# A change to a kernel

A Trainium2 kernel in raw Bass for eight cores. Each change is traced through the code before it is run; then its result is given, and at the end why.

## The inputs

From the reference program:

~~~python
kernel_name = 'mk_decoder_postln_d1_seqx_r4_a499a9'
~~~

The reference program's inputs, by name, type and shape, before any split over the cores:

~~~text
x: float32 [16, 256, 512]
ctx_2048: float32 [16, 256, 512]
L0_attn_Wqg: float32 [512, 3072]
L0_attn_Wkv: float32 [512, 3072]
L0_attn_Wo: float32 [2048, 512]
L0_attn_ls_iaw: float32 [16]
L0_attn_ls_hws: float32 [16]
L0_xattn_gamma: float32 []
L0_ffn_gate_up_packed: int32 [2816, 64]
L0_ffn_gate_up_scales: float16 [4, 2816]
L0_ffn_down_packed: int32 [512, 176]
L0_ffn_down_scales: float16 [11, 512]
~~~

## The kernel

This version passes the check below. Parts that the changes do not touch are left out, as marked.

~~~python
from contextlib import ExitStack
import numpy as np
import concourse.bass as bass
from concourse import mybir
P = 128
ALU = mybir.AluOpType
ACT = mybir.ActivationFunctionType
AXX = mybir.AxisListType.X
F32 = mybir.dt.float32
F16 = mybir.dt.float16
U16 = mybir.dt.uint16
I32 = mybir.dt.int32
# ... lines 13 to 45 left out
def attention_phase(nc, mem, xs, ident, ident16, x, w_qg, w_kv, w_o, ls_iaw, ls_hws, fw):
    B, T, D = x.shape
    H = ls_iaw.shape[0]
    DV = w_o.shape[0] // H
    DK = w_qg.shape[1] // H - DV
# ... lines 51 to 173 left out
    S = len(ORDER)
    OPENS = [all(g != k for g, _ in ORDER[:i]) for i, (k, _) in enumerate(ORDER)]
# ... lines 176 to 193 left out
    ALL_STAGES = [x for part in SPLITS for x in part]
    STAGE_NO = {x: n for n, x in enumerate(ALL_STAGES)}
    def stages_of(s, parts, of):
        all_ = SPLITS[s + 1] if s + 1 < len(SPLITS) else []
        return [(STAGE_NO[x], x) for i in parts
# ... lines 199 to 211 left out
    def sync(sp, asides):
        def load_x(b):
            sp.dma_start(xs[:, b], x[b].rearrange("(t p) d -> p t d", p=P)).then_inc(s_xin[b], 16)
        def load_weights(first, last):
            for n, (kind, i, kt, m) in list(enumerate(ALL_STAGES))[first:last]:
                if n >= FIRST:
                    sp.wait_ge(s_wlo, n - (FIRST if n < FIRST + STAGES else STAGES) + 1)
# ... lines 219 to 223 left out
                sp.dma_start(dst, src).then_inc(s_stage[slot_of(n)], 16)
# ... lines 225 to 227 left out
        sp.dma_start(ls[:, 0:H], ls_iaw.rearrange("(a h) -> a h", a=1)).then_inc(s_ls, 16)
        sp.dma_start(ls[:, H:2 * H], ls_hws.rearrange("(a h) -> a h", a=1)).then_inc(s_ls, 16)
        load_weights(4, FIRST)
        load_x(1)
        fw.load_scales(sp)
        at = FIRST
        for s, aside in enumerate(asides):
            last = min(sum(len(part) for part in SPLITS[:s + 1]) + STAGES - 1, len(ALL_STAGES))
# ... lines 236 to 239 left out
    def tensor(pe):
# ... lines 241 to 245 left out
        def project_first(kt):
            pe.wait_ge(s_wlo, STAGE_NO["w", 0, kt, 1] + 1)
            for kind in range(3):
                for t in range(TT):
                    if kt == 0 and kind == 0:
                        pe.wait_ge(s_xT, t + 1)
                    for n, (a, c) in enumerate(PASSES):
# ... lines 253 to 280 left out
        def transpose_qk(s, t, out):
# ... lines 282 to 289 left out
            for part in range(2):
                for c in range(QK // P):
                    j = part * (QK // P) + c
                    ins = nc.tensor.transpose(tr16[:, j * P:(j + 1) * P], qk_n[:, t, part, c * P:(c + 1) * P],
                                              ident16[:])
            ins.then_inc(s_tqk, 1)
        def scores(a, pair):
# ... lines 297 to 299 left out
            for jt in range(TT):
                for n, (kp, qp) in enumerate(PASSES):
                    for e in range(2):
                        rows = slice(e * DK, (e + 1) * DK)
                        ins = nc.tensor.matmul(sim[e][:, jt * T:(jt + 1) * T],
                                               qkT[rows, kp, 2 + pair, jt * P:(jt + 1) * P],
                                               qkT[rows, qp, pair, :], start=(n == 0), stop=(n == 2))
# ... lines 307 to 323 left out
        def transpose_o(u, t, attend, bank_used):
# ... lines 325 to 334 left out
            for part in range(2):
                for h in range(HG):
                    j = part * HG + h
                    ins = nc.tensor.transpose(tr16[:, j * P:(j + 1) * P], o_n[:, t, part, h * DV:(h + 1) * DV],
                                              ident16[:])
            ins.then_inc(s_tro, 1)
        def project_out(u, gap):
# ... lines 342 to 348 left out
            for t in range(TT):
                for h in range(HG):
                    for n, (op, wp) in enumerate(PASSES):
# ... lines 352 to 442 left out
    def scalar(act):
        def split_weights(s, parts, of=4):
            for n, (kind, i, kt, m) in stages_of(s, parts, of):
# ... lines 446 to 471 left out
        def attention(a, pair, gap=no_gap):
# ... lines 473 to 636 left out
    def vector(dve):
        def split_weights(s, parts, of=4):
            for n, (kind, i, kt, m) in stages_of(s, parts, of):
# ... lines 640 to 665 left out
        def norm(s, j):
            heads, t = (2 * HG if j < 2 else HG), j % 2
            dve.wait_ge(s_rno, 4 * s + j + 1)
            rows = raw[:, t, :]
            scale = rno[:, j, 0:heads].unsqueeze(2).broadcast_to([P, heads, 512 // heads])
            if j >= 2:
                rows = first[1][t][:] if s == 0 else rows
                nc.vector.tensor_tensor(v_n[:, s % 2, t, :].rearrange("p (h c) -> p h c", h=heads),
                                        rows.rearrange("p (h c) -> p h c", h=heads), scale, ALU.mult).then_inc(s_nat, 1)
                return
            nc.vector.tensor_tensor(rows.rearrange("p (h c) -> p h c", h=heads),
                                    rows.rearrange("p (h c) -> p h c", h=heads), scale, ALU.mult).then_inc(s_nrm, 1)
            dve.wait_ge(s_nrm, 2 * s + j + 1)
            nc.vector.tensor_copy(qk_n[:, t, HI, :], rows).then_inc(s_nhi, 1)
            dve.wait_ge(s_nhi, 2 * s + j + 1)
            nc.vector.tensor_tensor(qk_n[:, t, LO, :], rows, qk_n[:, t, HI, :], ALU.subtract).then_inc(s_nat, 1)
# ... lines 682 to 891 left out
    phase.S, phase.TT, phase.z_all = S, TT, TT * RESIDUALS[S]
# ... lines 893 to 895 left out
class FfnWeights:
# ... lines 897 to 902 left out
    def __init__(self, nc, mem, ident16, gate_up_packed, gate_up_scales, down_packed, down_scales):
        KT, HALF, words = gate_up_packed.shape
        J, _, down_words = down_packed.shape
        I, D = 2 * words, 4 * down_words
# ... lines 907 to 910 left out
        self.KT, self.J, self.I, self.D = KT, J, I, D
# ... lines 912 to 936 left out
    def load_scales(self, sp):
        sp.dma_start(self.gu_sc, self.gate_up_scales).then_inc(self.s_sld, 16)
    def load_gate_up(self, sp):
        for half in range(2):
            sp.dma_start(self.gu_pk[half * P // 2:(half + 1) * P // 2], self.gate_up_packed.rearrange("g b c -> b g c")
                         ).then_inc(self.s_gpk, 16)
    def load_down(self, sp):
        for half in range(2):
            sp.dma_start(self.dn_pk[half * P // 2:(half + 1) * P // 2], self.down_packed.rearrange("j b c -> b j c")
                         ).then_inc(self.s_dpk, 16)
        sp.dma_start(self.dn_scale, self.down_scales.rearrange("(a j) o -> a j o", a=1).broadcast_to([P, self.J, self.D])
                     ).then_inc(self.s_dsc, 16)
    def transpose_scales(self, pe, bank):
        pe.wait_ge(self.s_sld, 16)
        KT, J = self.KT, self.J
# ... lines 952 to 964 left out
    def make_shifts(self):
        for half in range(2):
            rows = slice(half * P // 2, (half + 1) * P // 2)
            for byte in range(2):
                ins = self.nc.vector.memset(self.to_low[rows, byte:byte + 1], 8 * byte + 4 * half)
        ins.then_inc(self.s_shift, 1)
    def digits(self, chunk):
        kind, a, b = self.CHUNKS[chunk]
        if kind == "gu":
            value = self.w_gu[:, b, a, :]
            return value, [(b, self.gu_words[:, a, :], value)]
        value = self.w_dn[:, HI, a:b, :]
        rows = value.rearrange("p j (e c) -> p j e c", e=2)
        return value.rearrange("p j o -> p (j o)"), [(e, self.dn_words[:, a:b, :], rows[:, :, e, :]) for e in range(2)]
    def decode(self, eng, chunk, stage):
        nc = self.nc
        value, parts = self.digits(chunk)
        size = value.shape[1]
        t = chunk - self.GU_CHUNKS
        if stage == self.DIGITS:
            if chunk == 0:
                eng.wait_ge(self.s_shift, 1)
                eng.wait_ge(self.s_gpk, 32)
            if t == 0:
                eng.wait_ge(self.s_dpk, 32)
            for byte, words, rows in parts:
                ins = nc.vector.tensor_scalar(rows.bitcast(U16), words, self.to_low[:, byte:byte + 1], 0xF,
                                              ALU.logical_shift_right, ALU.bitwise_and)
            ins.then_inc(self.s_raw, 1)
        elif stage == self.BITS:
            eng.wait_ge(self.s_raw, chunk + 1)
            nc.vector.tensor_scalar(value.bitcast(U16), value.bitcast(U16), 512.0, 28672.0, ALU.mult,
                                    ALU.add).then_inc(self.s_bits, 1)
        elif stage == self.VALUE:
            eng.wait_ge(self.s_bits, chunk + 1)
            nc.vector.tensor_scalar(value.bitcast(U16), value.bitcast(U16), 0x8E00, None,
                                    ALU.bitwise_and).then_inc(self.s_val, 1)
        elif stage == self.SCALE:
            _, a, b = self.CHUNKS[chunk]
            eng.wait_ge(self.s_val, chunk + 1)
            if t == 0:
                eng.wait_ge(self.s_dsc, 16)
            after(eng, self.s_dlo, t - 1)
            nc.vector.scalar_tensor_tensor(out=self.dn_prod[:, t % 2, 0:size], in0=value, scalar=self.DS,
                                           in1=self.dn_scale[:, a:b, :].rearrange("p j o -> p (j o)"), op0=ALU.mult,
                                           op1=ALU.mult).then_inc(self.s_prod, 1)
        elif stage == self.HIGH:
            eng.wait_ge(self.s_prod, t + 1)
            nc.scalar.activation(value, self.dn_prod[:, t % 2, 0:size], ACT.Copy).then_inc(self.s_dhi, 1)
        else:
            _, a, b = self.CHUNKS[chunk]
            eng.wait_ge(self.s_dhi, t + 1)
            nc.gpsimd.tensor_tensor(self.w_dn[:, LO, a:b, :].rearrange("p j o -> p (j o)"),
                                    self.dn_prod[:, t % 2, 0:size], value, ALU.subtract).then_inc(self.s_dlo, 1)
def cross_phase(nc, mem, xs, ident, fw, before, ctx_in, gamma):
    UNITS, _, L = ctx_in.shape
    DQ = 32
    HU = P // DQ
    LT = L // P
    HALF = P // 2
    KS = 3 * DQ
    SCALE = float(DQ) ** -0.5
    LN_EPS = 1e-5
    SLOTS = HU * LT
    T_AT = 13
    W_AT = T_AT + 4
    LTS = 2
    TILES = HU * LTS
    W_RING = 2 * LTS
    PAIR = 2 * LT
    TT = xs.shape[2]
    assert L == 512 and UNITS == 4
    def sb(name, shape, dt=F32):
        return mem.sb("c_" + name, shape, dt)
    def sem(name):
        return mem.sem("c_" + name)
    def sems(name, count=2):
        return [sem(f"{name}{u}") for u in range(count)]
    def loaded(sems, u):
        return sems[u % 2], 16 * (u // 2 + 1)
    cx = mem.view("ctx", [P, 2, L])
    c_parts = mem.view("ctx", [P, 2, 2, L], F16, at=4096)
    x_parts = [mem.view("scores", [P, 2, 2, L], F16, at=12288)] * 2 + [mem.view("x_parts", [P, 2, 2, L], F16)] * 2
    val = mem.view("x_parts", [P, L], at=4096)
    wsum = mem.view("x_parts", [P, L], at=6144)
    attn = mem.view("x_parts", [P, L])
    wide = mem.view("x_parts", [P, LT, HU, DQ], at=2048)
    wide_flat = mem.view("x_parts", [P, LT, P], at=2048)
    stk_x = [mem.view("raw", [P, HU, L], F16), mem.view("qk", [P, HU, L], F16),
# ... lines 1054 to 1060 stand in the diff
    w_hi = mem.view("v", [P, W_RING, L], F16)
    w_lo = mem.view("v", [P, W_RING, L], F16, at=4096)
    wgt = mem.view("scores", [P, 2, LT, L])
    mx = sb("mx", [P, 2, SLOTS])
    m16 = sb("m16", [PAIR, 2, P], F16)
    pick = sb("pick", [P, HU])
    inverse = sb("inverse", [P, LT, HU])
    small = sb("small", [P, 13])
    neg_half, gam, vre, rst = (small[:, i:i + 1] for i in range(4))
    held = small[:, 4:5]
    mv, st6 = small[:, 5:7], small[:, 7:13]
    score, scoreT, pv = mem.banks[0:2], mem.banks[2:4], mem.banks[4:6]
    inv, tr = mem.banks[6], mem.banks[7]
    positions = inv[:, 0:LT * HU].rearrange("p (l h) -> p l h", l=LT)
    tiles = tr[:].rearrange("p (l h d) -> p l h d", l=LT, h=HU)
    s_gam = sem("gamma_loaded")
# ... lines 1077 to 1083 stand in the diff
    s_ctr, s_vT, s_vlo = sem("ctx_transposed"), sem("values_copied"), sem("values_ready")
    s_wlo, s_wd = sem("weights_split"), sem("tile_weighed")
    s_sc, s_mx, s_mtr, s_m16 = (sem(n) for n in ("scores_ready", "maxima_ready", "maxima_transposed", "maxima_rounded"))
    s_scT, s_exp = sem("scoresT_ready"), sem("weights_ready")
    s_pv, s_vc = sem("values_summed"), sem("value_sums_copied")
    s_wsp, s_ri, s_inv = sem("weight_sums_picked"), sem("weight_sums_inverted"), sem("inverses_spread")
    s_wide, s_on = sem("inverses_widened"), sem("attention_ready")
    s_z, s_st, s_mv = sem("residual_added"), sem("row_stats"), sem("row_moments")
    s_vre, s_rst, s_x2 = sem("variance_guarded"), sem("row_rsqrt"), sem("x2_ready")
    ROUNDED_BY_VECTOR = 4
    s_whi = sem("weights_high")
    def has(u):
        return 0 <= u < UNITS
    END_AT = dict(copy0=26, copy1=32, pick=35, invert=35, widen=36, spread=37, attention=39, residual=40,
                  stats=41, moments=42, guard=42, rsqrt=42, norm=45)
    def unit_and(s, i, lag):
        return divmod(SLOTS * s + i - lag, SLOTS)
    def ending(s, i, what):
        u, at = unit_and(s, i, END_AT[what])
        return u if at == 0 and has(u) else None
    def rows_at(s, i, lag):
        u, at = unit_and(s, i, lag)
        return (u, at // PAIR) if at % PAIR == 0 and has(u) else None
    TRANSPOSED, ROUNDED = PAIR + 1, PAIR + 2
    def x_unit(u):
        return xs[:, u // TT, u % TT, :]
    def weights_at(s, i):
        return unit_and(s, i, T_AT)
    def sums_at(s, i):
        return unit_and(s, i, W_AT)
    ON_VECTOR, ON_SCALAR, ON_GPSIMD = range(3)
    DECODE_AT = [{}, {}, {}]
    ENGINE = {fw.HIGH: ON_SCALAR, fw.LOW: ON_GPSIMD}
    for chunk, at in enumerate(DECODE_SLOTS, EARLY_CHUNKS):
        for stage, slot in enumerate(at):
            DECODE_AT[ENGINE.get(stage, ON_VECTOR)].setdefault(slot, []).append((chunk, stage))
    def decode_at(engine, eng, s, i):
        for chunk, stage in DECODE_AT[engine].get(SLOTS * s + i, ()):
            fw.decode(eng, chunk, stage)
    def sync(sp):
        def load_gamma():
            sp.dma_start(gam[:], gamma.rearrange("(p c) -> p c", c=1).broadcast_to([P, 1])).then_inc(s_gam, 16)
        def load_ctx(u):
            if u >= 2:
                sp.wait_ge(s_clo, u - 1)
# ... lines 1129 to 1139 stand in the diff
            if u == 1:
                sp.wait_ge(before.s_tqk, before.TT * before.S)
            stack(u, x_parts[u], s_xhi, s_xlo, stk_x[u], X_ROWS, s_stkx)
        def maxima_row(u, pair):
            sp.wait_ge(s_m16, 2 * u + pair + 1)
            sp.dma_start(stk_x[u][KS:KS + 1, 2 * pair:2 * pair + 2, :].rearrange("o h (a q) -> o (h a) q", q=P),
                         m16[:, pair, :]).then_inc(s_mrow[pair], 16)
        return load_gamma, load_ctx, stack_ctx, stack_x, maxima_row
    def tensor(pe):
        def transpose_ctx(u):
            pe.wait_ge(*loaded(s_cin, u))
            for lt in range(LT):
                at = slice(lt * P, (lt + 1) * P)
                ins = nc.tensor.transpose(tr[:, at], cx[:, u % 2, at], ident[:])
# ... lines 1154 to 1162 stand in the diff
            nc.tensor.matmul(score[j % 2][:], stk_x[u][0:KS, h, qt * P:(qt + 1) * P], stk_c[0:KS, u, h, :],
                             start=True, stop=True).then_inc(s_sc, 1)
        def transpose_maxima(u, pair):
            pe.wait_ge(s_mx, SLOTS * u + PAIR * (pair + 1))
            if u == 0 and pair == 0:
                pe.wait_ge(before.s_ags, 2 * before.S)
            after(pe, s_m16, 2 * u + pair)
            after(pe, s_on, u - 1)
            nc.tensor.transpose(inv[0:PAIR, 0:P], mx[:, u % 2, PAIR * pair:PAIR * (pair + 1)],
                                ident[:]).then_inc(s_mtr, 1)
        def scores_T(u, j):
            h, lt = divmod(j, LT)
            if j % PAIR == 0:
                pe.wait_ge(s_mrow[j // PAIR], 16 * (u + 1))
            if j == 0:
                if u == 0:
                    pe.wait_ge(s_cst, 2)
                    pe.wait_ge(before.s_ags, 2 * before.S)
            after(pe, s_exp, SLOTS * u + j - 1)
            nc.tensor.matmul(scoreT[j % 2][:], stk_c[0:KS + 1, u, h, lt * P:(lt + 1) * P],
                             stk_x[u][0:KS + 1, h, :], start=True, stop=True).then_inc(s_scT, 1)
        def weigh(u, j):
            h, lt = divmod(j, LT)
            first, last = j % PAIR == 0, j % PAIR == PAIR - 1
            if j == 0:
                pe.wait_ge(s_vlo, u + 1)
                if u == 0:
                    pe.wait_ge(before.s_z, before.z_all)
            if first:
                after(pe, s_vc, 2 * (u - 1) + h // 2 + 1)
            bank = pv[h // 2]
            if lt < LTS:
                n = h * LTS + lt
                pe.wait_ge(s_wlo, TILES * u + n + 1)
                hi, lo = w_hi[:, n % W_RING, :], w_lo[:, n % W_RING, :]
                nc.tensor.matmul(bank[:], vT_hi[:, u, lt, h, :], hi, start=first, stop=False)
                nc.tensor.matmul(bank[:], vT_hi[:, u, lt, h, :], lo, start=False, stop=False)
                nc.tensor.matmul(bank[h * DQ:(h + 1) * DQ, :], vT_lo[:, u, lt, h, :], hi, start=False,
                                 stop=False).then_inc(s_wd, 1)
            else:
                pe.wait_ge(s_exp, SLOTS * u + j + 1)
                ins = nc.tensor.matmul(bank[:], vT[:, u, lt - LTS, h, :], wgt[:, h % 2, lt, :], start=first, stop=last)
                ins.then_inc(s_pv if last else s_wd, 1)
        def step(s, slots):
            for i in slots:
                if has(s):
                    scores(s, i)
                t, w = weights_at(s, i), sums_at(s, i)
                if has(t[0]):
                    scores_T(*t)
                if has(w[0]):
                    weigh(*w)
                row = rows_at(s, i, TRANSPOSED)
                if row:
                    transpose_maxima(*row)
                u = ending(s, i, "pick")
                if u is not None:
                    if u == 0:
                        pe.wait_ge(s_pk, 2)
                    pe.wait_ge(s_vc, 2 * (u + 1))
                    after(pe, s_on, u)
                    pe.wait_ge(s_m16, 2 * min(u + 2, UNITS))
                    for lt in range(LT):
                        ins = nc.tensor.matmul(positions[:, lt, :], wsum[:, lt * P:(lt + 1) * P], pick[:], start=True,
                                               stop=True)
                    ins.then_inc(s_wsp, 1)
                u = ending(s, i, "spread")
                if u is not None:
                    pe.wait_ge(s_wide, u + 1)
                    for lt in range(LT):
                        ins = nc.tensor.matmul(inv[:, lt * P:(lt + 1) * P],
                                               wide_flat[:, lt, :], ident[:], start=True, stop=True)
                    ins.then_inc(s_inv, 1)
        return transpose_ctx, step
    def scalar(act):
# ... lines 1238 to 1249 stand in the diff
            if u == 0:
                act.wait_ge(s_cst, 2)
            for h in range(HU):
                at = slice(h * DQ, (h + 1) * DQ)
                nc.scalar.activation(vT_hi[:, u, :, h, at], tiles[:, 0:LTS, h, :], ACT.Copy)
                ins = nc.scalar.activation(vT[:, u, :, h, at], tiles[:, LTS:, h, :], ACT.Copy)
            ins.then_inc(s_vT, 1)
        def exponential(u, j):
            h, lt = divmod(j, LT)
            if j % PAIR == PAIR - 1:
# ... lines 1260 to 1265 stand in the diff
                if u < ROUNDED_BY_VECTOR:
                    nc.scalar.activation(w_hi[:, n % W_RING, :], scoreT[j % 2][:], ACT.Exp, scale=SCALE)
            nc.scalar.activation(wgt[:, h % 2, lt, :], scoreT[j % 2][:], ACT.Exp, scale=SCALE).then_inc(s_exp, 1)
        def step(s, slots):
            for i in slots:
                t = weights_at(s, i)
                if has(t[0]):
                    exponential(*t)
                row = rows_at(s, i, ROUNDED)
                if row:
                    u, pair = row
                    after(act, s_mrow[pair], 16 * u)
                    act.wait_ge(s_mtr, 2 * u + pair + 1)
                    nc.scalar.activation(m16[:, pair, :], inv[0:PAIR, 0:P], ACT.Copy).then_inc(s_m16, 1)
                if SLOTS * s + i in X_AT:
                    x_high(UNITS - TT + X_AT.index(SLOTS * s + i))
                for pair in range(2):
                    u = ending(s, i, f"copy{pair}")
                    if u is not None:
                        act.wait_ge(s_pv, 2 * u + pair + 1)
                        after(act, s_on, u)
                        after(act, s_wsp, u)
                        mine = slice(pair * HALF, (pair + 1) * HALF)
                        others = slice((1 - pair) * HALF, (2 - pair) * HALF)
                        nc.scalar.activation(val[mine, :], pv[pair][mine, :], ACT.Copy)
                        nc.scalar.activation(wsum[others, :], pv[pair][others, :], ACT.Copy).then_inc(s_vc, 1)
                u = ending(s, i, "widen")
                if u is not None:
# ... lines 1294 to 1300 stand in the diff
        return ctx_high, x_high, copy_values, step
    def gpsimd(pool):
        for h in range(HU):
            for q in range(HU):
                if q != h:
                    for v in (vT, vT_hi):
                        nc.gpsimd.memset(v[:, :, :, h, q * DQ:(q + 1) * DQ], 1.0 if q == (h + HU // 2) % HU else 0.0)
        nc.gpsimd.memset(neg_half[:], -0.5).then_inc(s_cst, 1)
        pool.wait_ge(s_cst, 1)
        nc.gpsimd.memset(stk_c[KS:KS + 1, :, :, :], 1.0).then_inc(s_cst, 1)
        pool.wait_ge(s_cst, 2)
        nc.gpsimd.memset(pick[:], 0.0).then_inc(s_pkz, 1)
        pool.wait_ge(s_pkz, 1)
        for n, base in enumerate((HALF, -HALF)):
            if n:
                pool.wait_ge(s_pk, n)
            nc.gpsimd.affine_select(out=pick[:], in_=pick[:], compare_op=ALU.not_equal, fill=1.0, base=base,
                                    pattern=[[-DQ, HU]], channel_multiplier=1).then_inc(s_pk, 1)
        def ctx_low(u):
            pool.wait_ge(s_chi, u + 1)
            nc.gpsimd.tensor_tensor(c_parts[:, u % 2, LO, :], cx[:, u % 2, :], c_parts[:, u % 2, HI, :],
                                    ALU.subtract).then_inc(s_clo, 1)
        def x_low(u):
            pool.wait_ge(s_xhi, u + 1)
            nc.gpsimd.tensor_tensor(x_parts[u][:, u % 2, LO, :], x_unit(u), x_parts[u][:, u % 2, HI, :],
                                    ALU.subtract).then_inc(s_xlo, 1)
        def weights_low(u, j):
            h, lt = divmod(j, LT)
            n = h * LTS + lt
            pool.wait_ge(s_exp, SLOTS * u + j + 1)
            if u >= ROUNDED_BY_VECTOR:
                pool.wait_ge(s_whi, HU * LTS * (u - ROUNDED_BY_VECTOR) + n + 1)
            nc.gpsimd.tensor_tensor(w_lo[:, n % W_RING, :], wgt[:, h % 2, lt, :], w_hi[:, n % W_RING, :],
                                    ALU.subtract).then_inc(s_wlo, 1)
        def step(s, slots):
            for i in slots:
                u, j = weights_at(s, i)
                if has(u) and j % LT < LTS:
                    weights_low(u, j)
                if SLOTS * s + i in X_AT:
                    x_low(UNITS - TT + X_AT.index(SLOTS * s + i))
                u = ending(s, i, "rsqrt")
                if u is not None:
                    pool.wait_ge(s_vre, u + 1)
                    nc.gpsimd.tensor_tensor(rst[:], vre[:], neg_half[:], ALU.pow).then_inc(s_rst, 1)
                decode_at(ON_GPSIMD, pool, s, i)
        return ctx_low, x_low, step
    def vector(dve):
        def values_low(u):
            dve.wait_ge(s_vT, u + 1)
            for h in range(HU):
                ins = nc.vector.tensor_tensor(vT_lo[:, u, :, h, :], tiles[:, 0:LTS, h, :],
                                              vT_hi[:, u, :, h, h * DQ:(h + 1) * DQ], ALU.subtract)
            ins.then_inc(s_vlo, 1)
        def maximum(u, j):
            if j == 0:
                after(dve, s_mtr, 2 * (u - 1))
            dve.wait_ge(s_sc, SLOTS * u + j + 1)
            nc.vector.tensor_reduce(mx[:, u % 2, j:j + 1], score[j % 2][:], AXX, ALU.max,
                                    negate=True).then_inc(s_mx, 1)
        def weights_high(u, j):
            h, lt = divmod(j, LT)
            dve.wait_ge(s_exp, SLOTS * u + j + 1)
            nc.vector.tensor_copy(w_hi[:, (h * LTS + lt) % W_RING, :], wgt[:, h % 2, lt, :]).then_inc(s_whi, 1)
        def end_unit(f, what):
            x = x_unit(f)
            if what == "invert":
                dve.wait_ge(s_wsp, f + 1)
                after(dve, s_wide, f)
                nc.vector.reciprocal(inverse[:], positions).then_inc(s_ri, 1)
            elif what == "attention":
                dve.wait_ge(s_inv, f + 1)
                nc.vector.tensor_tensor(attn[:], val[:], inv[:], ALU.mult).then_inc(s_on, 1)
            elif what == "residual":
                if f == 0:
                    dve.wait_ge(s_gam, 16)
                dve.wait_ge(s_on, f + 1)
                nc.vector.scalar_tensor_tensor(out=x, in0=attn[:], scalar=gam[:, 0:1], in1=x, op0=ALU.mult,
                                               op1=ALU.add).then_inc(s_z, 1)
            elif what == "stats":
# ... lines 1381 to 1392 left out
        def step(s, slots):
            for i in slots:
# ... lines 1395 to 1397 left out
                if has(u) and u >= ROUNDED_BY_VECTOR and j % LT < LTS:
# ... lines 1399 to 1405 left out
    phase.SLOTS, phase.UNITS = SLOTS, UNITS
    phase.EXPS_END = SLOTS * UNITS + T_AT
    phase.ALL = SLOTS * (UNITS - 1) + END_AT["norm"] + 1
# ... lines 1409 to 1411 left out
def ffn_phase(nc, mem, xs, ident, fw, before, out):
    B, TT_B, D = xs.shape[1:]
    TT = B * TT_B
    TB = TT_B * P
    J, KT = fw.J, fw.KT
# ... lines 1417 to 1430 left out
    part = [mem.view("wo", [P, 2, 2, TB], at=2 * J * D), mem.view("stage", [P, 2, 2, TB], at=2 * 4 * fw.CHUNK)]
# ... lines 1432 to 1460 left out
    DOWN_IN_SLOTS = {g: [(n, t) for t in range(TT_B)] for n, g in enumerate(DOWN_SLOTS)}
# ... lines 1462 to 1467 left out
    downs = {x: n + 1 for n, x in enumerate(DOWN)}
# ... lines 1469 to 1471 left out
    def unit_at(g):
        return [u for u, at in enumerate(TRANSPOSE_AT) if at == g]
    def sync(sp):
        for t in range(TT):
            sp.wait_ge(s_out, t + 1)
            sp.dma_start(out.rearrange("(t p) d -> t p d", p=P)[t], z[:, t, :]).then_inc(s_sto, 16)
        sp.wait_ge(s_sto, 16 * TT)
    def tensor(pe):
# ... lines 1480 to 1486 left out
        def group_sums(n, p):
            b, j = divmod(n, J)
            h, m = p // 2, PAIRS * n + p
            if n == 0 and p == 0:
                pe.wait_ge(fw.s_val, fw.GU_CHUNKS)
                pe.wait_ge(before.s_mx, before.SLOTS * before.UNITS)
# ... lines 1493 to 1495 left out
            if m == WIDE + 2:
                pe.wait_ge(before.s_exp, before.SLOTS * before.UNITS)
            elif m == BLOCK + 2:
                pe.wait_ge(before.s_on, before.UNITS)
# ... lines 1500 to 1510 left out
        def down(n, t):
# ... lines 1512 to 1515 left out
            for c, (hp, wp) in enumerate(PASSES):
# ... lines 1517 to 1519 left out
        def slot(g):
# ... lines 1521 to 1527 left out
            if g == DOWN_SLOTS[0]:
                pe.wait_ge(fw.s_val, len(fw.CHUNKS))
                pe.wait_ge(fw.s_dlo, fw.DN_CHUNKS)
                pe.wait_ge(before.s_vc, 2 * before.UNITS)
# ... lines 1532 to 1542 left out
    def scalar(act):
# ... lines 1544 to 1547 left out
        def scale_even(n, p):
# ... lines 1549 to 1552 left out
            nc.scalar.activation(part[n % 2][:, h, p % 2, :], z_bank(m)[:, 0:TB], ACT.Copy,
# ... lines 1554 to 1596 left out
    def gpsimd(pool):
        def add_halves(n, h):
# ... lines 1599 to 1601 left out
            nc.gpsimd.tensor_tensor(gu[:, n % GU, h, :], part[n % 2][:, h, 0, :], part[n % 2][:, h, 1, :],
# ... lines 1603 to 1615 left out
        def slot(g):
            for h, lag in enumerate(ADD_LAGS):
# ... lines 1618 to 1639 left out
    def vector(dve):
# ... lines 1641 to 1646 left out
        def scale_odd(n, p):
# ... lines 1648 to 1651 left out
            half = part[n % 2][:, h, p % 2, :]
# ... lines 1653 to 1732 left out
def decoder_layer(nc, x, ctx, w_qg, w_kv, w_o, ls_iaw, ls_hws, gamma, gate_up_packed, gate_up_scales, down_packed,
                  down_scales, out):
    B, T, D = x.shape
    TT = T // P
    UNITS = B * TT
    with ExitStack() as stack:
# ... lines 1739 to 1746 left out
        S = attention.S
# ... lines 1748 to 1767 left out
        def _(sp):
            load_gamma, load_ctx, stack_ctx, stack_x, maxima_row = cross.sync(sp)
            asides = [lambda: (load_ctx(0), load_ctx(1)), load_gamma, lambda: stack_ctx(0),
                      lambda: (load_ctx(2), stack_ctx(1)), lambda: load_ctx(3), lambda: stack_ctx(2), lambda: stack_ctx(3)]
            attention.sync(sp, asides)
            sp.wait_ge(attention.s_wlo, attention.stages)
            fw.load_gate_up(sp)
# ... lines 1775 to 1782 left out
            sp.wait_ge(attention.s_x1, UNITS)
            fw.load_down(sp)
            for u in range(2, UNITS):
                maxima_row(u, 0)
                maxima_row(u, 1)
            ffn.sync(sp)
        @block.tensor
        def _(pe):
            attend, attend_last = attention.tensor(pe)
            transpose_ctx, step = cross.tensor(pe)
            for s in range(S):
                u = s - CTX_AT
                if 0 <= u < UNITS:
# ... lines 1796 to 1803 left out
        def _(act):
            attend, attend_last = attention.scalar(act)
            ctx_high, x_high, copy_values, step = cross.scalar(act)
            for s in range(S):
                u = s - CTX_AT
                if 0 <= u < UNITS:
# ... lines 1810 to 1833 left out
        def _(dve):
# ... lines 1835 to 1837 left out
            for s in range(S):
                u = s - CTX_AT
                if 0 <= u < UNITS:
# ... lines 1841 to 1847 left out
NCORES = 8
# ... lines 1849 to 1859 left out
def byte_order(packed):
    rows, words = packed.shape
    places = P // 2
    groups = 4 * words // places
    a = packed.view(np.uint8).reshape(2, rows // 2, groups, places)
    return np.ascontiguousarray(a.transpose(2, 3, 1, 0)).reshape(groups, places, rows).view(packed.dtype)
def kernel(x, ctx_2048, L0_attn_Wqg, L0_attn_Wkv, L0_attn_Wo, L0_attn_ls_iaw, L0_attn_ls_hws, L0_xattn_gamma,
# ... lines 1867 to 1881 left out
    rows = x.shape[0] // NCORES
    nc = bacc.Bacc("TRN2", target_bir_lowering=False, num_devices=1)
    build_program(nc, (rows,) + x.shape[1:], weights)
    maps = [{"in_x": x[c * rows:(c + 1) * rows], "in_ctx": ctx[c * rows:(c + 1) * rows],
# ... lines 1886 to 1888 left out
~~~

## The check

Each version is built for the chip and then run in the instruction-level simulator with its race detector on. The run must end, and the outputs must be finite and agree with the reference within bounds. A version can fail by a data race, a semaphore race, a deadlock, NaN or inf, wrong values, a read of memory that it has not written, or a refusal by the build. The simulator fills memory that was never written with NaN and refuses most reads of bytes that still belong to an earlier tile.

## Change 1, to the kernel above

~~~diff
--- before.py
+++ after.py
@@ -1054,7 +1054,7 @@
              mem.view("gate", [P, HU, L], F16), mem.view("gate", [P, HU, L], F16, at=4096)]
     stk_c = mem.view("stacks", [P, UNITS, HU, L], F16)
     X_ROWS, C_ROWS = (HI, HI, LO), (HI, LO, HI)
-    STACKED = 16 * len(X_ROWS) * HU
+    STACKED = 16 * len(X_ROWS) * HU // 2
     vT = sb("vT", [P, UNITS, LT - LTS, HU, P])
     vT_hi = sb("vT_hi", [P, UNITS, LTS, HU, P], F16)
     vT_lo = sb("vT_lo", [P, UNITS, LTS, HU, DQ], F16)
@@ -1077,7 +1077,7 @@
     s_cst = sem("constants")
     s_pkz, s_pk = sem("pick_zeroed"), sem("pick_made")
     s_cin = sems("ctx_loaded")
-    s_stkc, s_stkx = sems("ctx_stacked", UNITS), sems("x_stacked", UNITS)
+    s_stkc, s_stkx = ([sems(f"{name}{u}_pair", HU // 2) for u in range(UNITS)] for name in ("ctx_stacked", "x_stacked"))
     s_mrow = sems("maxima_row_loaded")
     s_chi, s_clo = sem("ctx_high"), sem("ctx_parts_ready")
     s_xhi, s_xlo = sem("x_high"), sem("x_parts_ready")
@@ -1129,11 +1129,12 @@
                 sp.wait_ge(s_ctr, u - 1)
             sp.dma_start(cx[:, u % 2, :], ctx_in[u]).then_inc(s_cin[u % 2], 16)
         def stack(u, parts, high, ready, stk, rows, stacked):
-            for g, part in sorted(enumerate(rows), key=lambda row: row[1]):
-                sp.wait_ge((high, ready)[part], u + 1)
-                for h in range(HU):
-                    sp.dma_start(stk[g * DQ:(g + 1) * DQ, h, :],
-                                 parts[h * DQ:(h + 1) * DQ, u % 2, part, :]).then_inc(stacked[u], 16)
+            for pair in range(HU // 2):
+                for g, part in sorted(enumerate(rows), key=lambda row: row[1]):
+                    sp.wait_ge((high, ready)[part], u + 1)
+                    for h in (2 * pair, 2 * pair + 1):
+                        sp.dma_start(stk[g * DQ:(g + 1) * DQ, h, :],
+                                     parts[h * DQ:(h + 1) * DQ, u % 2, part, :]).then_inc(stacked[u][pair], 16)
         def stack_ctx(u):
             stack(u, c_parts, s_chi, s_clo, stk_c[:, u], C_ROWS, s_stkc)
         def stack_x(u):
@@ -1154,9 +1155,10 @@
             ins.then_inc(s_ctr, 1)
         def scores(u, j):
             h, qt = divmod(j, LT)
+            if j % PAIR == 0:
+                pe.wait_ge(s_stkc[u][j // PAIR], STACKED)
+                pe.wait_ge(s_stkx[u][j // PAIR], STACKED)
             if j == 0:
-                pe.wait_ge(s_stkc[u], STACKED)
-                pe.wait_ge(s_stkx[u], STACKED)
                 if u == 0:
                     pe.wait_ge(before.s_silu, before.TT * before.S)
             after(pe, s_mx, SLOTS * u + j - 1)
@@ -1238,12 +1240,14 @@
         def ctx_high(u):
             act.wait_ge(*loaded(s_cin, u))
             if u >= 2:
-                act.wait_ge(s_stkc[u - 2], STACKED)
+                for pair in range(HU // 2):
+                    act.wait_ge(s_stkc[u - 2][pair], STACKED)
             nc.scalar.activation(c_parts[:, u % 2, HI, :], cx[:, u % 2, :], ACT.Copy).then_inc(s_chi, 1)
         def x_high(u):
             act.wait_ge(before.s_x1, u + 1)
             if u >= 2:
-                act.wait_ge(s_stkx[u - 2], STACKED)
+                for pair in range(HU // 2):
+                    act.wait_ge(s_stkx[u - 2][pair], STACKED)
             nc.scalar.activation(x_parts[u][:, u % 2, HI, :], x_unit(u), ACT.Copy).then_inc(s_xhi, 1)
         def copy_values(u):
             act.wait_ge(s_ctr, u + 1)
@@ -1260,6 +1264,8 @@
                 after(act, s_pv, 2 * u + j // PAIR)
             else:
                 after(act, s_wd, (PAIR - 1) * (2 * u + j // PAIR - 1) + j % PAIR + 1)
+            if u == 0 and j == PAIR - LTS:
+                act.wait_ge(s_stkx[1][1], STACKED)
             act.wait_ge(s_scT, SLOTS * u + j + 1)
             if lt < LTS:
                 n = h * LTS + lt
@@ -1294,7 +1300,8 @@
                     act.wait_ge(s_ri, u + 1)
                     after(act, s_inv, u)
                     if u == 0:
-                        act.wait_ge(s_stkx[UNITS - 1], STACKED)
+                        for n in range(HU // 2):
+                            act.wait_ge(s_stkx[UNITS - 1][n], STACKED)
                     nc.scalar.activation(wide, inverse[:].unsqueeze(3).broadcast_to([P, LT, HU, DQ]),
                                          ACT.Copy).then_inc(s_wide, 1)
                 decode_at(ON_SCALAR, act, s, i)
~~~

### Trace

1. The hunks, in order.
   - `STACKED` is halved: 16·3·4//2 = 96.
   - `s_stkc` and `s_stkx` go from one semaphore per unit to one per unit and head pair. That is 8 semaphores before and 16 after.
   - `stack` puts `pair` outermost and increments `stacked[u][pair]`.
   - `scores` waits per pair, at j = 0 and j = 8.
   - `ctx_high` and `x_high` wait for both pairs of unit u−2.
   - `exponential` gains a wait on `s_stkx[1][1]` at u = 0, j = PAIR − LTS.
   - `widen` waits for both pairs of `s_stkx[3]`.

2. Counts. For one pair, `stack` issues three row groups times two heads, which is 6 DMAs at 16 each, or 96. `STACKED` is 96. Each semaphore serves one unit and one pair, so it is filled once and every wait asks for its full value. No partial count can be met by other increments. The names are distinct ("ctx_stacked0_pair0" and so on). The growth is 8 semaphores; the total in use cannot be formed from the printed lines.

3. Order inside `stack`. For x, `sorted` gives g = 0, 1 (HI), then g = 2 (LO). For ctx it gives g = 0, 2 (HI), then g = 1 (LO). Pair 1's HI copies now follow the LO wait of pair 0. Can that wait need a copy not yet issued? `x_low(u)` waits only for `s_xhi`, and `ctx_low(u)` only for `s_chi`. Neither depends on the same unit's stacking, so there is no cycle.

4. Scores. LT = 4 and PAIR = 8. j = 0..7 reads heads 0 and 1, which pair 0 wrote. j = 8..15 reads heads 2 and 3 after the wait at j = 8. `scores_T(u, 8)` comes at slot 16u+21, after `scores(u, 8)` at slot 16u+8 on the same PE queue, so its rows 0..95 are covered. Row 96 is under `s_mrow` and disjoint from the stacked rows. The operands themselves are complete.

5. What the old j = 0 wait also covered. It held PE until all of unit u had been copied out of `x_parts[u]`, and later overwrites of those bytes could rely on it. Now PE learns of pair 1 only eight slots later. Each overlay of an `x_parts` buffer has to be checked.

6. Units 0 and 1 are in "scores" at 12288: unit 0 occupies 12288..14336 and unit 1 occupies 14336..16384. `wgt` is [P,2,4,512] F32, so `wgt[:, 1, 2]` starts at 12288 and `wgt[:, 1, 3]` at 14336. They are first written by `exponential(0, 6)` and `exponential(0, 7)`.
   - `scores_T(0, 6)` is at slot 13+6 = 19. Before it, PE passed unit 0's waits at slots 0 and 8 and `s_stkx[1][0]` at slot 16.
   - `s_stkx[1][1]` is waited on by PE only at slot 24. The new line `act.wait_ge(s_stkx[1][1], STACKED)` at j = 6 supplies exactly that. This overlay closes.
   - Can that wait hang? The old code needed all of `s_stkx[1]` at PE slot 16, ahead of slot 19. The new requirement is no earlier, so it adds no cycle.

7. Ring reuse of the parts. `ctx_high(2)` rewrites `c_parts[:, 0]` after both pairs of `s_stkc[0]`. `ctx_low(2)` follows through `s_chi`. `x_high(2)` and `x_high(3)` write the other buffer, "x_parts". These close.

8. Units 2 and 3 are in "x_parts": unit 2 at 0..2048 and unit 3 at 2048..4096. `val` at 4096 and `wsum` at 6144 do not touch them. `wide` is 4·4·32·4 = 2048 bytes at 2048, over unit 3. Its first writer waits for `s_stkx[3][0]` and `s_stkx[3][1]`, so this one closes.

9. `attn` is [P, 512] F32 at 0..2048, exactly over unit 2's HI (0..1024) and LO (1024..2048). Its first writer is "attention" for unit 0 at slot 39: `dve.wait_ge(s_inv, f + 1)` and then the `tensor_tensor` into `attn[:]`. Has every DMA of `stack_x(2)` finished reading by then?
   - `s_inv` 1 comes from PE's "spread" at slot 37. By then PE has run scores up to (2, 5) and passed `s_stkx[2][0]` at slot 32.
   - PE reaches `s_stkx[2][1]` only at j = 8, which is slot 40. Spread does not follow it.
   - Under the old code the slot-32 wait took all of `s_stkx[2]`, which ordered this write.

10. Other routes to `s_stkx[2][1]` before slot 39.
    - `x_high` waits for units u−2 = 0 and 1 only.
    - `widen(0)` at slot 36 waits for unit 3 only.
    - The chain picked, inverted, widened, spread (slots 35, 35, 36, 37) passes through PE work before slot 40.
    - DVE's scores by slot 39 reach at most (2, 7) by their slot index. The left-out DVE step lines could hold a wait, but no printed line shows one.
    
    Pair 1 of unit 2 reads partitions 64..127 of bytes 0..2048, and `attn` writes all 128 partitions there.

11. Does the wait on unit 3 order unit 2's reads through the queue? The Trainium skill's DMA page says completion is not FIFO per issuing engine and names the completion semaphore as the ordering an author has. It also says that, within one queue of one SDMA engine, a later completed descriptor implies earlier ones have finished reading. These copies have equal shapes (32 partitions, 16 engines), so on silicon the read may well be over, provided that unit 2 is issued before unit 3, in lines left out. A detector that follows semaphores gets no edge from `s_stkx[2][1]` to the `attn` write. The changed code itself waits for both pairs elsewhere, so it does not lean on queue order.

12. Weighing. Counts, operands, hang conditions and the unit 0, 1 and 3 overlays hold. The unordered pair is DVE's `attn` write for unit 0 against the SP DMAs reading unit 2's heads 2 and 3 from the same bytes. Values would probably be right, because those copies are likely issued long before. The forecast is a data race report, with some doubt over whether the detector credits queue order through unit 3's semaphores.

Verdict before the run: it fails with a data race (chance of passing: 25 in 100).

### Result

The version passed the check.

## Why change 1 passed

A near version failed with a data race:

~~~text
RaceCondition: Single-core race (core 0)
WRITE(r_scores) without proper synchronization with prior op READ(r_scores) that updates c_x_stacked1_pair1 to 48, but this WRITE only waited on c_x_stacked1_pair1 >= 0. The prior op is SDMA packets on HWDGE queue of SP (qSPDynamicHW) engines 0,1,2,3,4,5,6,7,8,9,10,11,12,13,14,15 (#128 on engine 0).
Prior Instruction I-261 :  SP DMACopy wait:S[c_x_high]>=2 out=[dt.float16@r_qk_set+66560:[[2048, 32], [1, 512]]] in=[dt.float16@r_scores_set+531456:[[8192, 32], [1, 512]]] queue=qSPDynamicHW mode=Copy oob_is_err=True cce_op=AluOpType.bypass single_packet=False ant_dge_precooked=False  update:S[c_x_stacked1_pair1]+=16
[cut]
~~~

From that version to this one:

~~~diff
--- before.py
+++ after.py
@@ -1265,4 +1265,6 @@
             else:
                 after(act, s_wd, (PAIR - 1) * (2 * u + j // PAIR - 1) + j % PAIR + 1)
+            if u == 0 and j == PAIR - LTS:
+                act.wait_ge(s_stkx[1][1], STACKED)
             act.wait_ge(s_scT, SLOTS * u + j + 1)
             if lt < LTS:
~~~

The easiest place to break was "scores" at 12288. `x_parts` for units 0 and 1 lie there under `wgt`: unit 1 fills 14336..16384, which is `wgt[:, 1, 3]`, written at u = 0, j = 7, slot 20. Before the change, PE's full wait on `s_stkx[1]` at slot 16 preceded that slot's `scores_T`. Now PE asks for `s_stkx[1][1]` only at slot 24. The added `act.wait_ge(s_stkx[1][1], STACKED)` at j = 6 restores the order.

The near version lacks only that wait and the `if` above it. I-261 reads partition 64, byte 14336, and brings `c_x_stacked1_pair1` to 48; the write waited for 0. The writer is cut; in the printed code the first write to those bytes after the stacking is j = 7's `wgt` write, and the wait added ahead of it on ACT's queue is the only difference from the version that passed.

For `attn` over unit 2's parts, `widen` waits for both pairs of `s_stkx[3]`, and `s_wide`, PE's spread and `s_inv` carry that to DVE. The rule is the Trainium skill's: a semaphore increment lands only after every earlier write from that SDMA engine. Slowest dims of 32 give k = 16, and I-261, of the same shape, lists engines 0 to 15. So unit 2's copies, if issued before unit 3's (that order is left out), are done. That the detector credits this is likely; the pass does not name it.

On a chip. No chip run of this version is shown, and a pass in the simulator leaves that open.

The trace in hindsight. Step 11 went wrong, and step 12 followed it. It said that a detector following semaphores "gets no edge from `s_stkx[2][1]`". It had cited the read order within a queue and equal shapes on 16 engines, then assumed without checking that the checker ignores them. Its last sentence, that the changed code "does not lean on queue order", is also wrong on this account: no printed line waits for `s_stkx[2][1]` before the `attn` write, so that write rests on unit 3's waits and the order on the engines.

It also missed the stronger sentence of the same page: the increment is strongly ordered behind every earlier write of its engine. `widen` waits for 96 on both `s_stkx[3]` semaphores, so every engine has reported for unit 3. With unit 2's copies earlier on those engines, their writes, and so their reads, are over. The page's warning against FIFO completion concerns a later copy on fewer engines, which the shapes here exclude.

Step 10's dismissal, "`widen(0)` at slot 36 waits for unit 3 only", is true as text but incomplete for the same reason. Step 6 was right: it found the overlay at j = 6 and 7 and the line that closes it. The recounts in steps 2, 4 and 9 hold.

To carry over. When one full-buffer wait is split per pair, check each later overwrite of the source buffer that relied on it. Before calling one unordered, see whether a full wait on later copies over the same SDMA engines already covers the earlier ones.
